# How the weighted expert tiles are written out to the `places` table in DRAM (GpSimd indirect DMA in the last layer's expert stage)

A Trainium2 kernel in raw Bass, reviewed for correctness before it was run.

## The reference

~~~python
import numpy as np
import jax
import jax.numpy as jnp
def _softmax(x, axis=-1):
    return jax.nn.softmax(x, axis=axis)
def _gelu(x):
    return jax.nn.gelu(x, approximate=True)
def _silu(x):
    return jax.nn.silu(x)
def _sigmoid(x):
    return jax.nn.sigmoid(x)
def _layernorm(x, axis=-1, eps=1e-05):
    m = jnp.mean(x, axis=axis, keepdims=True)
    v = jnp.var(x, axis=axis, keepdims=True)
    return (x - m) / jnp.sqrt(v + eps)
def _scatter_add(tgt, idx, src, axis=0):
    return tgt.at[idx].add(src)
def _segment_sum(src, seg, n):
    return jax.ops.segment_sum(src, seg, n)
kernel_name = 'mk_flamingo_gated_d2_seqx_r4_ef8174'
def setup_inputs(seed: int=0):
    np.random.seed(seed)
    _w = jnp.asarray
    def _rec_inputs():
        import jax
        import jax.numpy as jnp
        _rk = jax.random.key(seed)
        x = -0.0002928 + 1 * jax.random.normal(jax.random.fold_in(_rk, 1), (16, 112, 256), jnp.float32)
        _lenS = 112 - jax.random.randint(jax.random.fold_in(_rk, 7), (16,), 0, max(1, 112 // 4) + 1, jnp.int32)
        _lenS2 = 375 - jax.random.randint(jax.random.fold_in(_rk, 8), (16,), 0, max(1, 375 // 4) + 1, jnp.int32)
        _ctx_1024P = jax.random.normal(jax.random.fold_in(_rk, 11), (16, 16, 256), jnp.float32)
        _ctx_1024c = jax.random.dirichlet(jax.random.fold_in(_rk, 511), 0.3 * jnp.ones((16,), jnp.float32), (16, 375))
        _ctx_1024t = jnp.einsum('bsk,bkd->bsd', _ctx_1024c, _ctx_1024P)
        _ctx_1024t = _ctx_1024t * jax.lax.rsqrt(jnp.mean(jnp.square(_ctx_1024t)) + 1e-12) * 0.953939
        ctx_1024 = 4.13588e-05 + 0.999923 * (_ctx_1024t + 0.3 * jax.random.normal(jax.random.fold_in(_rk, 611), (16, 375, 256), jnp.float32))
        _g = jax.random.normal(jax.random.fold_in(_rk, 9001), (2, 2), jnp.float32)
        _g = jnp.sign(_g) * jnp.maximum(jnp.abs(_g), 1.0) + (_g == 0) * 1.0
        g_xattn = _g[0]
        g_ffn = _g[1]
        return (x, ctx_1024, g_xattn, g_ffn)
    x, ctx_1024, g_xattn, g_ffn = _rec_inputs()
    def _L0_xattn_setup():
        import jax, jax.numpy as jnp
        import numpy as np
        DIM = 256
        NUM_HEADS = 16
        DIM_HEAD = 64
        INNER = NUM_HEADS * DIM_HEAD
        SCALE = DIM_HEAD ** (-0.5)
        def _layernorm(x, gamma, beta, eps=1e-05):
            mu = jnp.mean(x, axis=-1, keepdims=True)
            var = jnp.mean(jnp.square(x - mu), axis=-1, keepdims=True)
            return (x - mu) * jax.lax.rsqrt(var + eps) * gamma + beta
        key = jax.random.key(seed)
        ks = jax.random.split(key, 8)
        B, SQ, SK = (2, 512, 1024)
        x = jax.random.normal(ks[0], (B, SQ, DIM), dtype=jnp.float32)
        context = jax.random.normal(ks[1], (B, SK, DIM), dtype=jnp.float32)
        ln_gamma = jnp.ones((DIM,), jnp.float32)
        ln_beta = jnp.zeros((DIM,), jnp.float32)
        w_q = jax.random.normal(ks[2], (DIM, INNER), dtype=jnp.float32) / np.sqrt(DIM)
        w_kv = jax.random.normal(ks[3], (DIM, 2 * INNER), dtype=jnp.float32) / np.sqrt(DIM)
        w_out = jax.random.normal(ks[4], (INNER, DIM), dtype=jnp.float32) / np.sqrt(INNER)
        b_out = jnp.zeros((DIM,), jnp.float32)
        gate = jnp.array([0.5], jnp.float32)
        return {'x': x, 'context': context, 'ln_gamma': ln_gamma, 'ln_beta': ln_beta, 'w_q': w_q, 'w_kv': w_kv, 'w_out': w_out, 'b_out': b_out, 'gate': gate}
    _L0_xattn_all = _L0_xattn_setup()
    _L0_xattn_in = {k: v for k, v in _L0_xattn_all.items() if k in ('ln_gamma', 'ln_beta', 'w_q', 'w_kv', 'w_out', 'b_out', 'gate')}
    del _L0_xattn_all
    def _L0_ffn_setup():
        import jax, jax.numpy as jnp
        import numpy as np
        B, N, D = (4, 512, 256)
        SPARSITY = 0.01
        key = jax.random.key(seed)
        k1, k2, k3 = jax.random.split(key, 3)
        x = jax.random.normal(k1, (B, N, D), dtype=jnp.float32)
        spatial = jax.random.normal(k2, (D, D), dtype=jnp.float32) * 0.02
        freq = jnp.fft.fft(spatial, axis=-1)
        k = int(D * SPARSITY)
        mag = jnp.abs(freq)
        kth = jax.lax.top_k(mag, k)[0][:, -1:]
        w_sparse = jnp.where(mag >= kth, freq, 0.0 + 0j)
        bias = jax.random.normal(k3, (D,), dtype=jnp.float32) * 0.01
        return {'x': x, 'w_freq_real': jnp.real(w_sparse).astype(jnp.float32), 'w_freq_imag': jnp.imag(w_sparse).astype(jnp.float32), 'bias': bias}
    _L0_ffn_all = _L0_ffn_setup()
    _L0_ffn_in = {k: v for k, v in _L0_ffn_all.items() if k in ('w_freq_real', 'w_freq_imag', 'bias')}
    del _L0_ffn_all
    def _L1_xattn_setup():
        import jax, jax.numpy as jnp
        import numpy as np
        B, S, D_IN, D_MODEL = (4, 512, 256, 256)
        key = jax.random.key(seed)
        ks = jax.random.split(key, 9)
        return {'q': jax.random.normal(ks[0], (B, S, D_IN), jnp.float32), 'k': jax.random.normal(ks[1], (B, S, D_IN), jnp.float32), 'v': jax.random.normal(ks[2], (B, S, D_IN), jnp.float32), 'Wq': jax.random.normal(ks[3], (D_IN, D_MODEL), jnp.float32) * 0.02, 'bq': jax.random.normal(ks[4], (D_MODEL,), jnp.float32) * 0.02, 'Wk': jax.random.normal(ks[5], (D_IN, D_MODEL), jnp.float32) * 0.02, 'bk': jax.random.normal(ks[6], (D_MODEL,), jnp.float32) * 0.02, 'Wv': jax.random.normal(ks[7], (D_IN, D_MODEL), jnp.float32) * 0.02, 'bv': jax.random.normal(ks[8], (D_MODEL,), jnp.float32) * 0.02}
    _L1_xattn_all = _L1_xattn_setup()
    _L1_xattn_in = {k: v for k, v in _L1_xattn_all.items() if k in ('Wq', 'bq', 'Wk', 'bk', 'Wv', 'bv')}
    del _L1_xattn_all
    def _L1_ffn_setup():
        import jax, jax.numpy as jnp
        import numpy as np
        ALPHA = 1.702
        LIMIT = 7.0
        EPS = 1e-05
        E = 16
        K = 4
        def _swiglu(h):
            x_glu = jnp.minimum(h[..., ::2], LIMIT)
            x_lin = jnp.clip(h[..., 1::2], LIMIT, LIMIT)
            return x_glu * jax.nn.sigmoid(ALPHA * x_glu) * (x_lin + 1.0)
        key = jax.random.key(seed)
        ks = jax.random.split(key, 7)
        B, T, H, I = (1, 512, 256, 256)
        x = jax.random.normal(ks[0], (B, T, H), jnp.float32)
        scale = jnp.ones((H,), jnp.float32)
        gate_w = jax.random.normal(ks[1], (E, H), jnp.float32) * 0.02
        gate_b = jnp.zeros((E,), jnp.float32)
        mlp1_w = jax.random.normal(ks[2], (E, 2 * I, H), jnp.float32) * 0.02
        mlp1_b = jax.random.normal(ks[3], (E, 2 * I), jnp.float32) * 0.02
        mlp2_w = jax.random.normal(ks[4], (E, H, I), jnp.float32) * 0.02
        mlp2_b = jax.random.normal(ks[5], (E, H), jnp.float32) * 0.02
        return dict(x=x, scale=scale, gate_w=gate_w, gate_b=gate_b, mlp1_w=mlp1_w, mlp1_b=mlp1_b, mlp2_w=mlp2_w, mlp2_b=mlp2_b)
    _L1_ffn_all = _L1_ffn_setup()
    _L1_ffn_in = {k: v for k, v in _L1_ffn_all.items() if k in ('scale', 'gate_w', 'gate_b', 'mlp1_w', 'mlp1_b', 'mlp2_w', 'mlp2_b')}
    del _L1_ffn_all
    return {'x': x, 'ctx_1024': ctx_1024, 'g_xattn': g_xattn, 'g_ffn': g_ffn, 'L0_xattn_ln_gamma': _L0_xattn_in['ln_gamma'], 'L0_xattn_ln_beta': _L0_xattn_in['ln_beta'], 'L0_xattn_w_q': _L0_xattn_in['w_q'], 'L0_xattn_w_kv': _L0_xattn_in['w_kv'], 'L0_xattn_w_out': _L0_xattn_in['w_out'], 'L0_xattn_b_out': _L0_xattn_in['b_out'], 'L0_xattn_gate': _L0_xattn_in['gate'], 'L0_ffn_w_freq_real': _L0_ffn_in['w_freq_real'], 'L0_ffn_w_freq_imag': _L0_ffn_in['w_freq_imag'], 'L0_ffn_bias': _L0_ffn_in['bias'], 'L1_xattn_Wq': _L1_xattn_in['Wq'], 'L1_xattn_bq': _L1_xattn_in['bq'], 'L1_xattn_Wk': _L1_xattn_in['Wk'], 'L1_xattn_bk': _L1_xattn_in['bk'], 'L1_xattn_Wv': _L1_xattn_in['Wv'], 'L1_xattn_bv': _L1_xattn_in['bv'], 'L1_ffn_scale': _L1_ffn_in['scale'], 'L1_ffn_gate_w': _L1_ffn_in['gate_w'], 'L1_ffn_gate_b': _L1_ffn_in['gate_b'], 'L1_ffn_mlp1_w': _L1_ffn_in['mlp1_w'], 'L1_ffn_mlp1_b': _L1_ffn_in['mlp1_b'], 'L1_ffn_mlp2_w': _L1_ffn_in['mlp2_w'], 'L1_ffn_mlp2_b': _L1_ffn_in['mlp2_b']}
def reference(x, ctx_1024, g_xattn, g_ffn, L0_xattn_ln_gamma, L0_xattn_ln_beta, L0_xattn_w_q, L0_xattn_w_kv, L0_xattn_w_out, L0_xattn_b_out, L0_xattn_gate, L0_ffn_w_freq_real, L0_ffn_w_freq_imag, L0_ffn_bias, L1_xattn_Wq, L1_xattn_bq, L1_xattn_Wk, L1_xattn_bk, L1_xattn_Wv, L1_xattn_bv, L1_ffn_scale, L1_ffn_gate_w, L1_ffn_gate_b, L1_ffn_mlp1_w, L1_ffn_mlp1_b, L1_ffn_mlp2_w, L1_ffn_mlp2_b):
    import jax
    import jax.numpy as jnp
    def _L0_xattn_ref(x, context, ln_gamma, ln_beta, w_q, w_kv, w_out, b_out, gate):
        import jax, jax.numpy as jnp
        import numpy as np
        DIM = 256
        NUM_HEADS = 16
        DIM_HEAD = 64
        INNER = NUM_HEADS * DIM_HEAD
        SCALE = DIM_HEAD ** (-0.5)
        def _layernorm(x, gamma, beta, eps=1e-05):
            mu = jnp.mean(x, axis=-1, keepdims=True)
            var = jnp.mean(jnp.square(x - mu), axis=-1, keepdims=True)
            return (x - mu) * jax.lax.rsqrt(var + eps) * gamma + beta
        B, SQ, _ = x.shape
        SK = context.shape[1]
        xn = _layernorm(x, ln_gamma, ln_beta)
        q = (xn @ w_q).reshape(B, SQ, NUM_HEADS, DIM_HEAD)
        kv = context @ w_kv
        k, v = jnp.split(kv, 2, axis=-1)
        k = k.reshape(B, SK, NUM_HEADS, DIM_HEAD)
        v = v.reshape(B, SK, NUM_HEADS, DIM_HEAD)
        scores = jnp.einsum('bqhd,bkhd->bhqk', q * SCALE, k)
        attn = jax.nn.softmax(scores, axis=-1)
        out = jnp.einsum('bhqk,bkhd->bqhd', attn, v).reshape(B, SQ, INNER)
        out = out @ w_out + b_out
        return out * jnp.tanh(gate[0])
    def _L0_ffn_ref(x, w_freq_real, w_freq_imag, bias):
        import jax, jax.numpy as jnp
        import numpy as np
        B, N, D = (4, 512, 256)
        SPARSITY = 0.01
        w = jax.lax.complex(w_freq_real, w_freq_imag)
        x_freq = jnp.fft.fft(x, axis=-1)
        y_freq = jnp.einsum('bnd,do->bno', x_freq, w)
        y = jnp.real(jnp.fft.ifft(y_freq, axis=-1))
        return y + bias
    def _L1_xattn_ref(q, k, v, Wq, bq, Wk, bk, Wv, bv):
        import jax, jax.numpy as jnp
        import numpy as np
        B, S, D_IN, D_MODEL = (4, 512, 256, 256)
        qp = jnp.einsum('bsd,de->bse', q, Wq) + bq
        kp = jnp.einsum('bsd,de->bse', k, Wk) + bk
        vp = jnp.einsum('bsd,de->bse', v, Wv) + bv
        scale = 1.0 / jnp.sqrt(jnp.asarray(kp.shape[-1], jnp.float32))
        logits = jnp.einsum('bqe,bke->bqk', qp, kp) * scale
        attn = jax.nn.softmax(logits, axis=-1)
        return jnp.einsum('bqk,bke->bqe', attn, vp)
    def _L1_ffn_ref(x, scale, gate_w, gate_b, mlp1_w, mlp1_b, mlp2_w, mlp2_b):
        import jax, jax.numpy as jnp
        import numpy as np
        ALPHA = 1.702
        LIMIT = 7.0
        EPS = 1e-05
        E = 16
        K = 4
        def _swiglu(h):
            x_glu = jnp.minimum(h[..., ::2], LIMIT)
            x_lin = jnp.clip(h[..., 1::2], LIMIT, LIMIT)
            return x_glu * jax.nn.sigmoid(ALPHA * x_glu) * (x_lin + 1.0)
        t = x * jax.lax.rsqrt(jnp.mean(x * x, axis=-1, keepdims=True) + EPS) * scale
        g = jnp.einsum('bth,eh->bte', t, gate_w) + gate_b
        vals, idx = jax.lax.top_k(g, K)
        w = jax.nn.softmax(vals, axis=-1)
        route = jnp.sum(jax.nn.one_hot(idx, E, dtype=t.dtype) * w[..., None], axis=-2)
        route_e = jnp.moveaxis(route, -1, 0)
        def step(acc, p):
            w1, b1, w2, b2, r = p
            h = jnp.einsum('bth,ih->bti', t, w1) + b1
            s = _swiglu(h)
            y = jnp.einsum('bti,hi->bth', s, w2) + b2
            return (acc + r[..., None] * y, None)
        acc, _ = jax.lax.scan(step, jnp.zeros_like(x), (mlp1_w, mlp1_b, mlp2_w, mlp2_b, route_e))
        return x + acc
    x = x + jnp.tanh(g_xattn[0]) * _L0_xattn_ref(_layernorm(x, axis=-1), ctx_1024, L0_xattn_ln_gamma, L0_xattn_ln_beta, L0_xattn_w_q, L0_xattn_w_kv, L0_xattn_w_out, L0_xattn_b_out, L0_xattn_gate)
    x = x + jnp.tanh(g_ffn[0]) * _L0_ffn_ref(_layernorm(x, axis=-1), L0_ffn_w_freq_real, L0_ffn_w_freq_imag, L0_ffn_bias)
    x = x + jnp.tanh(g_xattn[1]) * _L1_xattn_ref(_layernorm(x, axis=-1), ctx_1024, ctx_1024, L1_xattn_Wq, L1_xattn_bq, L1_xattn_Wk, L1_xattn_bk, L1_xattn_Wv, L1_xattn_bv)
    x = x + jnp.tanh(g_ffn[1]) * _L1_ffn_ref(_layernorm(x, axis=-1), L1_ffn_scale, L1_ffn_gate_w, L1_ffn_gate_b, L1_ffn_mlp1_w, L1_ffn_mlp1_b, L1_ffn_mlp2_w, L1_ffn_mlp2_b)
    return x
_drawn_inputs = setup_inputs
def setup_inputs(seed=0):
    import zlib
    import numpy as np
    out = dict(_drawn_inputs(seed))
    spreads = {'g_ffn': (-1.0, 0.2),
     'L0_xattn_ln_gamma': (1.0, 0.2),
     'L0_xattn_ln_beta': (0.0, 0.1),
     'L0_xattn_b_out': (0.0, 0.1),
     'L1_ffn_scale': (1.0, 0.2),
     'L1_ffn_gate_b': (0.0, 0.1)}
    factors = {'L1_xattn_bq': 25.011, 'L1_xattn_bk': 64.0, 'L1_ffn_mlp2_b': 2.745}
    for name, (base, spread) in spreads.items():
        noise = np.random.default_rng([zlib.crc32(name.encode()), seed]).standard_normal(out[name].shape)
        drawn = base * np.exp(spread * noise) if base else spread * noise
        out[name] = jnp.asarray(drawn.astype(out[name].dtype))
    for name, factor in factors.items():
        out[name] = (out[name] * factor).astype(out[name].dtype)
    return out
~~~

## The kernel before

This version passed the check below.

Parts that the change does not touch are left out, as marked.

~~~python
from contextlib import ExitStack
import numpy as np
import concourse.bass as bass
from concourse import mybir
F32 = mybir.dt.float32
F32R = mybir.dt.float32r
I32 = mybir.dt.int32
ALU = mybir.AluOpType
ACT = mybir.ActivationFunctionType
AX = mybir.AxisListType
B, TQ, D = 16, 112, 256
SK = 375
KT = D // 128
NH, DH = 16, 64
NP = NH // 2
INNER = NH * DH
KEYT, NKEY = 125, 3
SKE = SK + 1
NE, TOPK = 16, 4
HID = 256
HT = HID // 128
TILE = 128
REGION = B * TQ + TILE
LISTS = 256
NONE = NE * REGION // TILE
PLACE, WEIGHT = range(2)
PLACES = B * TQ * TOPK
PLANNED = (B - 3, B - 1)
SURE = [((b + 1) * TQ * TOPK - NE * (TILE - 1) + TILE - 1) // TILE for b in PLANNED]
N_A = SURE[0]
N_B = PLACES // TILE - N_A
N_P = NE
AB_WIDTH = 40
TILES = N_A + N_B + N_P
TILE_A, TILE_B, TILE_P = 0, N_A, N_A + N_B
B_FIRST = SURE[1] - SURE[0]
ORDER = (list(range(N_A + B_FIRST)) + [TILE_P + n for n in range(N_P)] + [TILE_B + n for n in range(B_FIRST, N_B)])
XB, YB = 6, 10
GROUP = 12
DEPTH = 6
TURN = (4, 5, 2, 6, 0, 1, 3, 7, 8, 9, 10, 11, 12, 13, 14, 15)
ON_KV = {0: 11, 1: 12, 2: 13, 3: 14, 4: 15, 5: 16, 7: 17, 9: 18, 11: 19, 13: 20, 15: 21}
ON_S = {6: 16, 8: 17, 10: 18, 12: 19, 14: 20}
S_USE = {n: i for i, n in enumerate(ON_S)}
S_AT = {at: n for n, at in ON_S.items()}
TILE_SLOTS = [at for at in range(22, 48) for _ in range(1 + int(at % 3 == 0))]
TILE_SLOTS += [48, 49, 50] + [at for at in range(51, 56) for _ in range(2)]
SLOT_TILES = {at: [k for k, a in enumerate(TILE_SLOTS) if a == at] for at in TILE_SLOTS}
EPS = 1e-5
ALPHA, LIMIT = 1.702, 7.0
class Event:
    def __init__(self, handle, per, unit=1):
        self.handle, self.per, self.unit = handle, per, unit
    def wait_ge(self, eng, step, k, shift=0):
        n = step.off + shift
        fixed = (self.per * n + k) * self.unit
        if step.reg is None:
            if fixed > 0:
                eng.wait_ge(self.handle, fixed)
# ... lines 60 to 63 left out
class Step:
# ... lines 65 to 71 left out
    def index(self):
        return self.off if self.reg is None else self.reg + self.off
class Chain:
    def __init__(self, eng, semaphore):
# ... lines 76 to 89 left out
PERIOD = 2 * NP
BATCH = [Step(None, b, b % 2) for b in range(B)]
def due(slot, at):
    b, rest = divmod(slot - at, PERIOD)
    return BATCH[b] if rest == 0 and 0 <= b < B else None
def also(slot, at, last):
    if slot == PERIOD * (B - 1) + last:
        return BATCH[B - 1]
    found = due(slot, at)
    return None if found is BATCH[B - 1] else found
def build(nc, x, ctx, g_xattn, g_ffn, ln_gamma, ln_beta, w_q, w_kv, w_out, b_out, gate, w_re, w_im,
          ffn_bias, Wq1, bq1, Wk1, bk1, Wv1, bv1, rms_scale, gate_w, gate_b, mlp1_w, mlp1_b, mlp2_w,
          mlp2_b, dft, out):
    top = ExitStack()
    with top:
        def sb(name, shape, dt=F32, scope=top):
            return scope.enter_context(nc.sbuf_tensor(name, shape, dt))
        def sem(name):
            return top.enter_context(nc.semaphore(name))
# ... lines 109 to 119 left out
        with ExitStack() as place:
            tile_bufs = {name: sb(name, [128, n, w], dt, place) for name, n, w, dt in (
                ("tT_hi", 2, 2 * D, F32R), ("tT_lo", 2, 2 * D, F32R), ("u", 2, D, F32), ("sg", 2, D, F32),
                ("s_f", 2, D, F32), ("ysb", YB, D, F32), ("xg", XB, D, F32),
                ("listed", TILE, 2, F32), ("owner_i", 1, 4 * AB_WIDTH + N_P, I32))}
        arena = sb("arena", [128, 8 * 1024])
# ... lines 126 to 133 left out
        entries = nc.dram_tensor("entries", (LISTS, TILE * 2), F32).ap()
        rows_by_expert = nc.dram_tensor("rows_by_expert", ((NONE + 1) * TILE, D), F32).ap()
        places = nc.dram_tensor("places", (PLACES + LISTS * TILE, D), F32).ap()
        b1_row = nc.dram_tensor("b1_row", (2 * NE, HID), F32).ap()
        base = nc.dram_tensor("base", (B * TQ, D), F32).ap()
# ... lines 139 to 150 left out
        def pair(name):
            return top.enter_context(nc.psum_tensor(name, [128, 2, 512], F32))
        banks = (pair("ps_kv"), pair("ps_s"), pair("ps_pt"), pair("ps_ot"))
        ROOMS = [(stage_w, n) for n in range(4)] + [(arena, n) for n in range(8)] + [(arena, n) for n in range(4)]
        WB = [banks[1][:, n, :] for n in range(2)]
# ... lines 156 to 193 left out
def program(nc, sb, event, sem, banks, ident, k_low, qx_lo, zeros, earlier, ones, seen, sel, tile_f, wkv, stage_w, tile_bufs,
# ... lines 195 to 199 left out
    with scope:
# ... lines 201 to 206 left out
        xnT = t("xnT", [128, KT, TQ])
        ctxT_hi, ctxT_lo, ctx_in = [None] * 2, [None] * 2, [None] * 3
        ctxT_hi[0] = t("ctxT_hi0", [128, KT, SKE], F32R)
        ctxT_lo[0] = t("ctxT_lo0", [128, KT, SKE], F32R)
# ... lines 211 to 253 left out
        GAMMA, BETA, BQ, BK, RMS = range(5)
# ... lines 255 to 281 left out
        e_tiles = t("e_tiles", [TQ, NE])
        done_by = t("done_by", [TQ, YB, 12])
        n_e, full, take, todo = (t(name, [TQ, NE]) for name in ("n_e", "full", "take", "todo"))
        span = t("span", [TQ, 2, NE])
# ... lines 286 to 289 left out
        first_i, first_p_i = t("first_i", [TQ, 1], I32), t("first_p_i", [TQ, 1], I32)
        done_i, pad_i = t("done_i", [TQ, YB], I32), t("pad_i", [TQ, NE], I32)
        place_i, plan_p = t("place_i", [128, TILES], I32), t("plan_p", [TQ, 1])
        weight = t("weight", [128, TILES])
# ... lines 294 to 296 left out
        KV = [ps_kv[:, n, :] for n in range(2)]
        OT = ps_ot[:, 0, :]
        TL = ps_ot[:, 1, :]
        w1, w2 = ([w_e[:, :, n + i, :, :] for i in range(2)] for n in (0, 2))
        xg, tT_hi, tT_lo, u, sg, s_f, ysb, listed = (
            tile_bufs[name] for name in ("xg", "tT_hi", "tT_lo", "u", "sg", "s_f", "ysb", "listed"))
        owner_i = tile_bufs["owner_i"][0:1, 0, :]
        T, H, Y = S, PT, OT
# ... lines 305 to 322 left out
        f_x = [sem(f"f_x{n}") for n in range(XB)]
        f_z = [sem(f"f_z{n}") for n in range(YB)]
        f_zb = [sem(f"f_zb{n}") for n in range(B)]
        f_out, c_sum = sem("f_out"), Count(sem("c_sum"))
# ... lines 327 to 369 left out
        PASSES = ((0, 0), (0, 1), (1, 0))
# ... lines 371 to 375 left out
        AT_S = [2 * p for p in range(NP)]
        AT_PT = [2 * p + 3 for p in range(NP)]
        AT_O = [2 * p + 4 for p in range(NP)]
        KV_AT = (("v", 1, 0), ("x", 0, -5), ("k", 2, 1), ("q", 0, -3), ("r", 0, 36), ("k", 7, 10),
# ... lines 380 to 382 left out
        KV_ONCE = [("w", 2 * n + half, B - 1, at) for n, at in ON_KV.items() for half in range(2)]
# ... lines 384 to 387 left out
        T_EARLY = {20: 0, 22: 1, 29: 6, 30: 8, 32: 9, 34: 10}
        T_LATE = {22: 2, 24: 3, 25: 4, 26: 5, 29: 7}
        AT_T0A = 19
        FIRST, LAST = AT_LN, PERIOD * (B - 1) + 56
        LAST_BODY = PERIOD * (B - 1)
        AT_ZEROS, AT_FILL, AT_BIAS = 5, 20, 24
        AT_SEND = (41, 42, 43, 44)
        ZERO = BATCH[0]
# ... lines 396 to 399 left out
        AT_PLAN = {PLANNED[0]: tuple(range(41, 51)), PLANNED[1]: (40, 41, 41, 42, 42, 43, 43, 44, 44, 45)}
        AT_LIST_P, AT_LIST = 46, {PLANNED[0]: 52, PLANNED[1]: 47}
        KV_ORDER = [(kind, n, step.off) for slot in range(FIRST, LAST) for step, kind, n in kv_groups(slot)]
        KV_USE = {use: i for i, use in enumerate(KV_ORDER)}
        KV_HI, KV_LO, ONLY_DVE = [0], [0], "enpol"
# ... lines 405 to 407 left out
        Q_MOVES, K_MOVES = 2 * 16, 2 * 16
# ... lines 409 to 414 left out
        TL_READ = {0: (0, 1), 1: (1, 1), 2: (1, 2), 3: (2, 2), 4: (3, 3), 5: (4, 4), 6: (5, 4),
# ... lines 416 to 421 left out
        ST_WK, ST_RE, ST_IM, ST_COS, ST_SIN, ST_NSIN, ST_A, ST_B = range(0, 8 * KT, KT)
        SETUP = (9, 10, 11, 12, 14, 15, 17)
        AT_GATES = 2
        AT_SPLIT = (-3, 1, -1, 3)
        AT_GW = 3 * KT
        FULL = [k for k in range(TILES) if ORDER[k] < TILE_P]
        PAD_AT = tuple(range(N_A - 4, N_A + 4))
        FULL_AT = {k: n for n, k in enumerate(FULL)}
        LISTED = [KV_LO[KV_USE["l", 0, b] + 1] for b in PLANNED]
        LISTED_P = KV_LO[KV_USE["p", 0, PLANNED[1]] + 1]
        OWNED = [KV_LO[KV_USE["o", 0, b] + 1] for b in PLANNED]
        BY_PE = (1, 4, 6, 9, 12)
        ADDS = ([b for b in range(B) if b not in BY_PE], BY_PE)
# ... lines 435 to 455 left out
        N_STAGE, N_W, N_VEC = 8 + HT, 6, 11
        @block.sync
        def _(eng):
# ... lines 459 to 504 left out
            STAGED = (((ST_WK, Wk1), (ST_A, Wq1)), ((ST_RE, w_re), (ST_COS, dft[0])),
# ... lines 506 to 560 left out
            for n in range(12, NE):
                wait_turned(eng, n - 8)
                load_expert(eng, n)
            for n in (10, 11):
                wait_turned(eng, n)
            for k in range(TILES):
                if k == XB:
                    store_base(B - 2)
                if k == 27:
                    store_base(B - 1)
                if k in (0, N_A):
                    eng.wait_ge(kv_dve, OWNED[plan_of(k)])
                    eng.wait_ge(f_sent_rows, 16 * TOPK * (PLANNED[plan_of(k)] + 1))
                if k == N_A + B_FIRST:
                    eng.wait_ge(f_zero, 16 * NE)
                c_turn.wait_ge(eng, k - XB + 1)
                start = eng.value_load(owner_i[0:1, start_of(k):start_of(k) + 1], min_val=0, max_val=NONE * TILE)
                eng.dma_start(xg[:, k % XB, :], rows_by_expert[bass.ds(start, TILE), :]).then_inc(f_x[k % XB], 16)
                if k in PAD_AT:
                    eng.wait_ge(s_pad, 1)
                    first = PAD_AT.index(k) * NE // len(PAD_AT)
                    for e in range(first, first + NE // len(PAD_AT)):
                        end = eng.value_load(pad_i[0:1, e:e + 1], min_val=0, max_val=NE * REGION - TILE)
                        eng.dma_start(rows_by_expert[bass.ds(end, TILE), :],
                                      rows_by_expert[NONE * TILE:(NONE + 1) * TILE, :]).then_inc(f_zero, 16)
            eng.wait_ge(f_base, 16 * B)
            eng.dma_start(base_sb[0:TQ, :, :], base.rearrange("(b t) d -> t b d", t=TQ)).then_inc(f_base_in, 16)
            eng.wait_ge(s_plan, 4)
            _, landed = nc.values_load_multi_w_load_instructions(
                done_i[0:1, :], engines=[mybir.EngineType.SP], min_val=16, max_val=16 * 12)
            for n in range(YB):
                eng.wait_ge(f_z[n], landed[n])
            for b in range(B):
                eng.dma_start(zb[0:TQ, b, :],
                              places[b * TQ * TOPK:(b + 1) * TQ * TOPK, :].rearrange("(t c) d -> t (c d)", c=TOPK)
                              ).then_inc(f_zb[b], 16)
            added = [0, 0]
            for b in range(B):
                n = int(b in ADDS[1])
                added[n] += 1
                c_add[n].wait_ge(eng, added[n])
                eng.dma_start(out[b, :, :], base_sb[0:TQ, b, :]).then_inc(f_out, 16)
            for n in range(YB):
                eng.wait_ge(f_z[n], 16 * len(range(n, TILES, YB)))
            eng.wait_ge(f_out, 16 * B)
        @block.gpsimd
        def _(eng):
            for n, c in ((GAMMA, ln_gamma), (BETA, ln_beta)):
                eng.dma_start(cols[:, n, :], c.rearrange("(k p) -> p k", p=128),
                              allow_slow_non_contiguous=True).then_inc(ld_ln, 16)
            for n, value in enumerate((-0.5, EPS, 1.5)):
                eng.memset(consts[:, n:n + 1], value)
            eng.memset(ident[:, :], 0.0).then_inc(s_ident, 1)
            eng.memset(earlier[:, :, :], 1.0).then_inc(s_zero, 1)
            eng.wait_ge(s_ident, 1)
            eng.affine_select(out=ident[:, :], in_=ident[:, :], compare_op=ALU.not_equal, fill=1.0,
                              base=0, pattern=[[-1, 128]], channel_multiplier=1).then_inc(s_ident, 1)
            eng.memset(ones[:, :], 1.0)
            eng.memset(b1_r[:, :].bitcast(F32), 0.0)
            eng.memset(sel[:, :].bitcast(F32), 0.0)
            eng.memset(before[:, :], 1.0)
            eng.memset(seen[:, :], 0.0)
            for c in range(TOPK):
                eng.memset(choice[:, c:c + 1], float(c))
            eng.iota(region_i[:, :], pattern=[[REGION, NE]], base=0, channel_multiplier=0)
            eng.iota(small_i[:, 0:NE], pattern=[[TILE, NE]], base=TILE, channel_multiplier=0)
            eng.iota(small_i[:, NE:2 * NE], pattern=[[REGION // TILE, NE]], base=0, channel_multiplier=0)
            eng.iota(small_i[:, 2 * NE:2 * NE + 1], pattern=[[0, 1]], base=0, channel_multiplier=1
                     ).then_inc(s_zero, 1)
            eng.wait_ge(s_zero, 2)
            eng.tensor_copy(region[:, :], region_i[:, :])
            eng.tensor_copy(steps[:, :], small_i[0:TQ, 0:NE])
            eng.tensor_copy(e_tiles[:, :], small_i[0:TQ, NE:2 * NE])
            eng.tensor_copy(tile_f[:, :], small_i[:, 2 * NE:2 * NE + 1])
            for n in range(YB):
                for j in range(12):
                    eng.memset(done_by[:, n, j:j + 1], float(n + YB * j))
            eng.affine_select(out=before[:, :], in_=before[:, :], compare_op=ALU.is_gt, fill=0.0,
                              base=0, pattern=[[1, TQ]], channel_multiplier=-1)
            eng.affine_select(out=earlier[:, :, :], in_=earlier[:, :, :], compare_op=ALU.is_gt, fill=0.0,
                              base=0, pattern=[[1, NE], [-1, NE]], channel_multiplier=0)
            for par in range(2):
                for k in range(KT):
                    for c in ctxT:
                        last = eng.memset(c[par][:, k, SK:SKE].bitcast(F32), 0.0)
            last.then_inc(s_zero, 1)
            def tail(g):
                tb = due(g, 21)
                if tb:
                    e_xb.done(eng.tensor_tensor(xb1[:, :], x1[:, :], rows[0:TQ, 1, :], ALU.add))
                tb = due(g, 22)
                if tb:
                    e_mv_t.wait_ge(eng, tb, 2)
                    e_rs_t.done(eng.tensor_tensor(ln_t[:, 9:10], ln_t[:, 8:9], consts[0:TQ, 0:1], ALU.pow))
                tb = due(g, 32)
                if tb:
                    e_n3.wait_ge(eng, tb, 1)
                    if tb.off:
                        eng.wait_ge(kv_dve, KV_LO[KV_USE["e", 0, tb.off - 1] + 1])
                    e_pool.done(eng.tensor_tensor(xm[:, :], n3[:, :],
                                                  gt[0:TQ, 6:7].broadcast_to([TQ, D]), ALU.mult))
                    e_pool.wait_ge(eng, tb, 1)
                    e_xb.done(eng.tensor_tensor(xm[:, :], xm[:, :], x3[:, :], ALU.add))
            def tail_end(g):
                tb = due(g, 19)
                if tb:
                    e_mv_t.wait_ge(eng, tb, 1)
                    e_rs_t.done(eng.tensor_tensor(ln_t[:, 9:10], ln_t[:, 8:9], consts[0:TQ, 0:1], ALU.pow))
                tb = due(g, 24)
                if tb:
                    e_xb.done(eng.tensor_tensor(xb2[:, :], x2[:, :], rows[0:TQ, 2, :], ALU.add))
                tb = due(g, 30)
                if tb:
                    e_mv_t.wait_ge(eng, tb, 3)
                    e_rs_t.done(eng.tensor_tensor(ln_t[:, 10:12], ln_t[:, 8:10],
                                                  consts[0:TQ, 0:1].broadcast_to([TQ, 2]), ALU.pow))
                tb = due(g, 34)
                if tb:
                    if tb.off:
                        eng.wait_ge(f_sent, 16 * TOPK * tb.off)
                        eng.wait_ge(f_sent_rows, 16 * TOPK * tb.off)
                    e_n.wait_ge(eng, tb, 3)
                    for c in range(TOPK):
                        eng.tensor_scalar(entry[:, c, PLACE:PLACE + 1], tile_f[0:TQ, :], float(TOPK),
                                          float(tb.off * TQ * TOPK + c), ALU.mult, ALU.add)
                    e_sent.done(eng.tensor_tensor(row[:, :], tn[:, :], row_rms[0:TQ, :], ALU.mult))
                tb = due(g, 38)
                if tb:
                    eng.wait_ge(kv_dve, KV_LO[use_of(tb, "r", 0) + 1])
                    e_seen.done(eng.tensor_tensor(seen[:, :], seen[:, :], mask[:, :], ALU.add))
                for c in range(TOPK):
                    tb = due(g, AT_SEND[c])
                    if tb:
                        e_at.wait_ge(eng, tb, 1)
                        e_sent.wait_ge(eng, tb, 1)
                        if tb.off == 0 and c == 0:
                            eng.wait_ge(f_filled, 16)
                        eng.indirect_dma_start(
                            entries.rearrange("n (t k) -> (n t) k", k=2),
                            bass.IndirectOffsetOnAxis(at[:, c:c + 1], 0), entry[:, c, :], None
                            ).then_inc(f_sent, 16)
                        eng.indirect_dma_start(
                            rows_by_expert[:, :], bass.IndirectOffsetOnAxis(at[:, c:c + 1], 0), row[:, :], None
                            ).then_inc(f_sent_rows, 16)
                if g == AT_ZEROS:
                    eng.memset(zeros, 0.0).then_inc(s_fill, 1)
                if g == AT_FILL:
                    eng.wait_ge(s_su, len(SETUP))
                    eng.memset(filler[:, :, :], 0.0)
                    eng.iota(filler_i[:, :], pattern=[[1, 2 * TILE]], base=PLACES, channel_multiplier=2 * TILE
                             ).then_inc(s_fill, 1)
                    eng.wait_ge(s_fill, 2)
                    eng.tensor_copy(filler[:, :, PLACE], filler_i[:, :]).then_inc(s_fill, 1)
            def tile(k):
                j = k - 6
                if 0 <= j < TILES:
                    n = ORDER[j]
                    eng.wait_ge(kv_dve, listed_by(j))
                    c_yb.wait_ge(eng, j + 1)
                    eng.indirect_dma_start(places[:, :], bass.IndirectOffsetOnAxis(place_i[:, n:n + 1], 0),
                                           ysb[:, j % YB, :], None).then_inc(f_z[j % YB], 16)
            def lists(g):
                if g == PERIOD * PLANNED[1] + AT_LIST_P:
                    eng.wait_ge(s_plan, 2)
                    eng.wait_ge(kv_pe, use_of(BATCH[PLANNED[0]], "l", 0) + 1)
                    eng.wait_ge(f_sent, 16 * TOPK * B)
                    eng.indirect_dma_start(listed[0:N_P, :, :].rearrange("p n k -> p (n k)"), None, entries[:, :],
                                           bass.IndirectOffsetOnAxis(first_p_i[0:N_P, :], 0)
                                           ).then_inc(f_list_p, 16)
                for which, tb in enumerate(BATCH[b] for b in PLANNED):
                    if g != PERIOD * tb.off + AT_LIST[tb.off]:
                        continue
                    wide = (N_A, N_B)[which]
                    eng.wait_ge(s_plan, (1, 3)[which])
                    if which:
                        eng.wait_ge(kv_pe, use_of(tb, "p", 0) + 1)
                    else:
                        wait_turned(eng, 11)
                    eng.wait_ge(f_sent, 16 * TOPK * (tb.off + 1))
                    eng.indirect_dma_start(listed[0:wide, :, :].rearrange("p n k -> p (n k)"), None, entries[:, :],
                                           bass.IndirectOffsetOnAxis(first_i[0:wide, :], 0)
                                           ).then_inc(f_list[which], 16)
            for g in range(FIRST, LAST):
                if g == AT_BIAS:
                    eng.wait_ge(ld_b1, 32)
                    eng.dma_start(b1_r[0:2 * NE, :], b1_row[:, :]).then_inc(f_bias, 16)
                nx = due(g, AT_LN)
                if nx:
                    e_mv_h.wait_ge(eng, nx, 1)
                    e_rs_h.done(eng.tensor_tensor(ln_h[:, 9:10], ln_h[:, 8:9], consts[0:TQ, 0:1], ALU.pow))
                for k in SLOT_TILES.get(g - LAST_BODY, ()):
                    tile(k)
                tail(g)
                for p in range(NP):
                    st = due(g, AT_S[p] + 1)
                    if st:
                        e_rinv.wait_ge(eng, st, p + 1)
                        e_prob.done(eng.tensor_tensor(
                            prob[0:TQ, p % 2, :, :], prob[0:TQ, p % 2, :, :],
                            rinv[:, 2 * p:2 * p + 2].unsqueeze(2).broadcast_to([TQ, 2, SK]), ALU.mult))
                if g == AT_XN:
                    eng.wait_ge(ld_ln, 32)
                    eng.tensor_scalar(cols[:, GAMMA, :], cols[:, GAMMA, :], -0.5, None, ALU.mult
                                      ).then_inc(s_gamma, 1)
                if g == AT_GATES:
                    eng.wait_ge(s_gates, 2)
                    for n, c in enumerate((5, 2, 1)):
                        eng.tensor_scalar(rows[:, n, :], rows[:, n, :], gt[:, c:c + 1], None, ALU.mult)
                    eng.tensor_scalar(cols[:, RMS, :], cols[:, RMS, :], -0.5, None, ALU.mult)
                    eng.tensor_scalar(row_rms[:, :], row_rms[:, :], -0.5, None, ALU.mult)
                    eng.tensor_scalar(gt[:, 6:7], gt[:, 3:4], -0.5, None, ALU.mult)
                    eng.tensor_scalar(cols[:, BQ, :], cols[:, BQ, :], scale_1, None, ALU.mult
                                      ).then_inc(s_rows, 1)
                    eng.wait_ge(s_rows, 1)
                nx = due(g, AT_XB0)
                if nx:
                    e_x.wait_ge(eng, nx, 1)
                    e_tl_dve.wait_ge(eng, nx, 1, -1)
                    e_xb0.done(eng.tensor_tensor(xb0[:, :], x_in[:, nx.par, :], rows[0:TQ, 0, :],
                                                 ALU.add))
                tail_end(g)
                for n, turn in ((1, 3), (3, 4)):
                    if g == AT_SPLIT[n]:
                        eng.wait_ge(s_wkv, turn)
                        eng.tensor_tensor(w_kv_part(wkv_lo, n), w_kv_part(w_kv_in, n),
                                          w_kv_part(wkv_hi, n).bitcast(F32), ALU.subtract
                                          ).then_inc(s_wkv_lo[n], 1)
                lists(g)
            for k in range(len(TILE_SLOTS), TILES + DEPTH):
                tile(k)
        @block.scalar
        def _(eng):
            for n in range(2):
                eng.dma_start(wq[:, :, n * 512:(n + 1) * 512],
                              w_q.rearrange("(k p) n -> p k n", p=128)[:, :, n * 512:(n + 1) * 512]
                              ).then_inc(ld_wq[n], 16)
            def split(n):
                eng.wait_ge(ld_wkv[n], 16)
                eng.activation(w_kv_part(wkv_hi, n), w_kv_part(w_kv_in, n), ACT.Copy).then_inc(s_wkv, 1)
            def projection(step, kind, n):
                if kind in ONLY_DVE:
                    return
                use = use_of(step, kind, n)
                bank = KV[use % 2]
                eng.wait_ge(kv_pe, use + 1)
                if kind == "x":
                    for k in range(KT):
                        ins = eng.activation(xnT[:, k, :], bank[:, k * TQ:(k + 1) * TQ], ACT.Identity,
                                             bias=cols[:, BETA, k:k + 1], scale=cols[:, GAMMA, k:k + 1])
                if kind == "r":
                    ins = eng.activation(rT[:, :], bank[0:NE, 0:TQ], ACT.Copy)
                if kind == "w":
                    if n == 2 * 1:
                        e_xb0.wait_ge(eng, BATCH[B - 1], 1)
                    ins = eng.activation(split_place(n // 2, n % 2, 0), bank[:, :], ACT.Copy)
                if kind == "c":
                    ins = eng.activation(ctxT_hi[step.par][:, n, 0:SK], bank[:, 0:SK], ACT.Copy)
                if kind == "q":
                    for head in range(2):
                        own = slice(64 * head, 64 * head + 64)
                        ins = eng.activation(
                            qx_hi[own, head, n * NP // 2:(n + 1) * NP // 2, :].rearrange("p a t -> p (a t)"),
                            bank[own, 0:NP // 2 * TQ], ACT.Copy, scale=scale_h)
                if kind == "k":
                    eng.activation(kx[:, n, 0, :], bank[:, 0:SKE], ACT.Copy)
                    ins = eng.activation(kx[0:64, n, 1, :], bank[64:128, 0:SKE], ACT.Copy)
                if kind == "v":
                    ins = eng.activation(v_hi[0:KEYT, n % NKEY, n // NKEY * 512:(n // NKEY + 1) * 512],
                                         bank[0:KEYT, :], ACT.Copy)
                ins.then_inc(kv_act, 1)
            def exponents(st, p):
                e_max.wait_ge(eng, st, p + 1)
                e_pt_pe.wait_ge(eng, st, p - 1)
                for half in range(2):
                    h = 2 * p + half
                    e_exp.done(eng.activation(prob[0:TQ, p % 2, half, :], S[0:TQ, half, 0:SK], ACT.Exp,
                                              bias=negmax[:, h:h + 1], accum_out=rowsum[:, h:h + 1]))
            def normed(tb, n):
                e_tl.wait_ge(eng, tb, n + 1)
                e_tl_act.done(eng.activation(nT[:, :, :].rearrange("p k t -> p (k t)"),
                                             TL[:, 0:KT * TQ], ACT.Copy, scale=-0.5))
            def tail(g):
                tb = due(g, 22)
                if tb:
                    normed(tb, 1)
                tb = due(g, 24)
                if tb:
                    normed(tb, 3)
                tb = due(g, 28)
                if tb:
                    e_bias1.wait_ge(eng, tb, 1)
                    e_tl_act.done(eng.activation(prob1[:, :], TL[0:TQ, 0:SK], ACT.Exp,
                                                 bias=sm1[:, 3:4], accum_out=sm1[:, 4:5]))
                tb = due(g, 29)
                if tb:
                    e_tl.wait_ge(eng, tb, 7)
                    e_tl_act.done(eng.activation(prob1T[:, :, :].rearrange("p k t -> p (k t)"),
                                                 TL[0:KEYT, 0:NKEY * TQ], ACT.Copy))
                tb = due(g, 30)
                if tb:
                    e_tl.wait_ge(eng, tb, 8)
                    e_tl_act.done(eng.activation(cT[:, :, :].rearrange("p k t -> p (k t)"),
                                                 TL[:, 0:KT * TQ], ACT.Copy))
            def tail_end(g):
                tb = due(g, 25)
                if tb:
                    e_tl.wait_ge(eng, tb, 5)
                    for k in range(KT):
                        last = eng.activation(qk_hi[:, k, :], TL[:, k * TQ:(k + 1) * TQ],
                                              ACT.Identity, bias=kbq[:, k:k + 1])
                    e_tl_act.done(last)
                tb = due(g, 31)
                if tb:
                    e_tl.wait_ge(eng, tb, 10)
                    for k in range(KT):
                        last = eng.activation(tT[:, k, :],
                                              TL[:, k * TQ:(k + 1) * TQ],
                                              ACT.Copy, scale=cols[:, RMS, k:k + 1])
                    e_tl_act.done(last)
                tb = due(g, 35)
                if tb:
                    e_gmax.wait_ge(eng, tb, 1)
                    e_gexp.done(eng.activation(rk[:, 1, :], gl[:, :], ACT.Exp, bias=rs[:, 0:1]))
            def tile(k):
# ... lines 885 to 893 left out
                if 0 <= j < TILES:
                    n = ORDER[j]
                    eng.wait_ge(kv_dve, listed_by(j))
                    c_y.wait_ge(eng, j + 1)
                    if j >= YB:
                        eng.wait_ge(f_z[j % YB], 16 * (j // YB))
                    c_yb.done(eng.activation(ysb[:, j % YB, :], Y[:, 0:D], ACT.Copy,
                                             scale=weight[:, n:n + 1]))
            for g in range(FIRST, LAST):
# ... lines 903 to 950 left out
        def _(eng):
            ch, ct = Chain(eng, s_ch), Chain(eng, s_ct)
            eng.memset(qx_lo[64:128, :, :, :].bitcast(F32), 0.0).then_inc(s_low, 1)
            def setup(n):
# ... lines 955 to 958 left out
                if n == 2:
                    eng.tensor_copy(nT[:, :, :], cols[:, BQ, :].unsqueeze(2).broadcast_to([128, KT, TQ]))
                    ins = eng.tensor_scalar(wqk[:, :, :].rearrange("p k n -> p (k n)"), TL[:, :],
                                            scale_1, None, ALU.mult)
                if n == 3:
                    eng.tensor_scalar(qbk[:, :], TL[:, 0:KT], scale_1, None, ALU.mult)
                    eng.tensor_copy(kbq[:, :], TL[:, KT:2 * KT])
                    for m in range(HT):
# ... lines 967 to 974 left out
                if n in (4, 5):
                    ins = eng.tensor_scalar(stage[:, at:at + KT, :].rearrange("p k n -> p (k n)"),
                                            TL[:, :], 1.0 / D, None, ALU.mult)
                if n == 6:
                    ins = eng.tensor_copy(fmix[:, :, :].rearrange("p k n -> p (k n)"), TL[:, :])
# ... lines 980 to 1066 left out
            def tail_first(g):
# ... lines 1068 to 1089 left out
                if tb:
# ... lines 1091 to 1097 left out
                    e_seen.wait_ge(eng, tb, 0)
                    e_mask.done(eng.tensor_scalar(mask[:, :], rk[:, 0, :], TOPK - 0.5, None, ALU.is_lt))
            def tail(g):
                tb = due(g, 20)
                if tb:
# ... lines 1103 to 1108 left out
                    stats(ct, x1[:, :], ln_t)
                    e_mv_t.done(eng.tensor_scalar(ln_t[:, 8:9], ln_t[:, 7:8], EPS, None, ALU.add))
                tb = due(g, 22)
                if tb:
# ... lines 1113 to 1117 left out
                    stats(ct, x2[:, :], ln_t)
                    e_mv_t.done(eng.tensor_scalar(ln_t[:, 8:9], ln_t[:, 7:8], EPS, None, ALU.add))
                tb = due(g, 29)
                if tb:
# ... lines 1122 to 1143 left out
            def tail_end(g):
# ... lines 1145 to 1162 left out
                if tb:
# ... lines 1164 to 1169 left out
                    stats(ct, x3[:, :], ln_t)
                    eng.tensor_scalar(ln_t[:, 8:9], ln_t[:, 7:8], EPS, None, ALU.add)
                    e_mv_t.done(eng.tensor_scalar(ln_t[:, 9:10], ln_t[:, 7:8], 1.0 + EPS, EPS * EPS,
                                                  ALU.mult, ALU.add))
# ... lines 1174 to 1206 left out
            def make_plan(tb, n):
# ... lines 1208 to 1217 left out
                if n == 1 and not early:
# ... lines 1219 to 1225 left out
                    ct.wait_ge()
                    ct(eng.tensor_scalar(plan_p[:, :], sums[:, 0:1], float(TILE), None, ALU.mult))
                    eng.tensor_copy(first_p_i[:, :], sums[:, 0:1]).then_inc(s_plan, 1)
                if n == 3:
# ... lines 1230 to 1251 left out
                if n == 7:
                    ct(eng.tensor_scalar(plan[:, 0:1], sums[:, 1:2], NE - 1.0, None, ALU.min))
                    ct(eng.tensor_scalar(sums[:, 2:3], sums[:, 1:2], NE - 0.5, NONE - float(SURE[1] - N_A),
                                         ALU.is_ge, ALU.mult))
# ... lines 1256 to 1268 left out
                if n == 9 and not early:
                    ct(eng.tensor_scalar(sums[:, 0:1], span[:, 1, NE - 1:NE], float(N_A + N_P),
                                         float(N_A + B_FIRST + N_P), ALU.add, ALU.max))
                    ct.wait_ge()
                    ct(eng.tensor_tensor(done_by[:, :, :], sums[:, 0:1].unsqueeze(2).broadcast_to([TQ, YB, 12]),
                                         done_by[:, :, :], ALU.is_gt))
                    ct.wait_ge()
                    ct(eng.tensor_reduce(span[:, 0, 0:YB], done_by[:, :, :], AX.X, ALU.add))
                    ct.wait_ge()
                    eng.tensor_scalar(done_i[:, :], span[:, 0, 0:YB], 16.0, None, ALU.mult).then_inc(s_plan, 1)
            def tile(k):
                x, s, own = turns(k)
# ... lines 1281 to 1285 left out
                if 0 <= j < TILES:
                    c_s.wait_ge(eng, j - 1)
                    c_h.wait_ge(eng, j + 1)
                    c_u.done(eng.tensor_scalar(u[:, j % 2, :], H[:, j % 2, 0:HID], LIMIT, None, ALU.min))
                j = k - 2
                if 0 <= j < TILES:
# ... lines 1292 to 1709 left out
_INS = ["x", "ctx_1024", "g_xattn", "g_ffn", "L0_xattn_ln_gamma", "L0_xattn_ln_beta", "L0_xattn_w_q",
# ... lines 1711 to 1714 left out
def kernel(**inputs):
# ... lines 1716 to 1719 left out
    def give(name, a):
        a = np.ascontiguousarray(a)
        arrays[name] = a
        args.append(nc.dram_tensor(name, a.shape, mybir.dt.from_np(a.dtype), kind="ExternalInput").ap())
    for name in _INS:
        give(f"in_{name}", inputs[name])
    jk = (np.arange(D)[:, None] * np.arange(D)[None, :]) % D
    angle = 2.0 * np.pi * jk / D
    give("dft", np.stack([np.cos(angle), np.sin(angle), -np.sin(angle)]).astype(np.float32))
    out = nc.dram_tensor("out_0", (B, TQ, D), F32, kind="ExternalOutput").ap()
# ... lines 1730 to 1733 left out
~~~

## The change

In the last layer each tile of 128 routed rows goes through its expert, is scaled by the routing weight into `ysb`, and is scattered by row index into the DRAM table `places`. The sync engine later reads that table back as `zb`, and the four choices of each token are added to `base_sb`. This version issues the scatter with `compute_op=ALU.add`, so the DMA adds each row to what its place holds instead of overwriting it. The index lists, rings and semaphores stay as they were.

~~~diff
--- before.py
+++ after.py
@@ -717,9 +717,9 @@
                     n = ORDER[j]
                     eng.wait_ge(kv_dve, listed_by(j))
                     c_yb.wait_ge(eng, j + 1)
                     eng.indirect_dma_start(places[:, :], bass.IndirectOffsetOnAxis(place_i[:, n:n + 1], 0),
-                                           ysb[:, j % YB, :], None).then_inc(f_z[j % YB], 16)
+                                           ysb[:, j % YB, :], None, compute_op=ALU.add).then_inc(f_z[j % YB], 16)
             def lists(g):
                 if g == PERIOD * PLANNED[1] + AT_LIST_P:
                     eng.wait_ge(s_plan, 2)
                     eng.wait_ge(kv_pe, use_of(BATCH[PLANNED[0]], "l", 0) + 1)
~~~

## The check

The check is the build for the chip, then a run in the instruction-level simulator with its race detector on. The run must end, and the outputs must be finite and agree with the reference within bounds. The ways it can end:

A. it passes
B. a data race: two accesses to the same memory (SBUF, PSUM or DRAM) that nothing orders, a PSUM bank conflict among them
C. a semaphore race: a wait that different increments can meet, or an increment or clear that is not ordered with a wait and can change what the wait sees
D. deadlock or hang: instructions wait on each other for ever, whether the build finds the cycle, the simulator stops, or the run times out
E. NaN or inf turns up in an output or on the way
F. wrong values: finite, but they differ from the reference by more than the check allows
G. a read of memory that was never written or still holds another tile's data, or an access out of bounds
H. the build refuses the kernel: no space, an operand or instruction that the hardware rules do not allow, or a check of the builder such as low-precision accumulation
I. the chip stops the program with an error

## The review, before the run

The change turns one write into a read-modify-write. The first question is therefore what `places` holds when a tile lands, and the second is whether two accumulates can meet on one row.

**Contents of `places` (least trusted).** It is declared as `nc.dram_tensor("places", (PLACES + LISTS * TILE, D), F32)` with no kind and no data. In the code shown it has one writer, the scatter in the GpSimd `tile(k)`, and one reader, the `zb[0:TQ, b, :]` load on sync. With the plain scatter this sufficed, because each of the 16·112·4 = 7168 real places was written before it was read.

An accumulate reads the destination first, so every row now needs a defined starting value. None is given:
- The zero writes under `f_zero` go to `rows_by_expert[bass.ds(end, TILE), :]`.
- The filler built at `AT_FILL` holds list entries, not rows of `places`.
- Before the scatter, `tile(k)` waits only on `eng.wait_ge(kv_dve, listed_by(j))` and `c_yb.wait_ge(eng, j + 1)`. No wait could order a clear of `places` ahead of it, so a hidden clear is unlikely too.

The simulator fills unwritten memory with NaN. Tile 0 therefore computes NaN + y for its 128 rows, and the same happens to all 72 tiles. The `zb` load carries NaN for every token, and adding it to `base_sb` makes all of `out` NaN. If DRAM happened to start at zero, the result would be right.

**Two accumulates on one row.** The Trainium skill's page "DMA: Bandwidth & Descriptors" says a repeated index in one accumulating DMA loses addends, and that overlapping accumulates lose updates.
- Real places are `TOPK*t + b*TQ*TOPK + c`, unique for each token and choice.
- Filler places are `PLACES + 256*p + i` with p < 128 and i < 256. They are 32768 distinct values, equal to `LISTS * TILE`.
- For tiles without an owner, N_A = 34, SURE[1] = 41 and N_B = 22, so at most 15 tiles are spare. The term `NONE - float(SURE[1] - N_A)` appears to move them to separate lists from 240 on, below 256.
- A partial tile uses the list after the expert's full ones. REGION is 1920, or 15 lists, which covers 14 full tiles plus one.

No row should be hit twice, so the accumulate adds no overlap that the overwrite lacked.

**Early read-back.** Sync waits `f_z[n] >= landed[n]` before loading `zb`. Tiles beyond that count should write only filler rows at or above 7168, while the load covers rows below 7168. This is unchanged.

**Semaphore counts.** TILES = 34 + 22 + 16 = 72 and YB = 10. Slots 0 and 1 get 8 DMAs and the others get 7, each adding 16. The last wait is `16 * len(range(n, TILES, YB))`, which agrees. The increment is still 16, so neither a hang nor a new semaphore race follows.

**Reuse of `ysb`.** ScalarE waits `eng.wait_ge(f_z[j % YB], 16 * (j // YB))` before it rewrites a slot. Completion of the accumulate implies that its source was read. Safe.

**Build rules.** An accumulating DMA must be issued from GpSimd, and this one is. Source and destination are both F32, so nothing is cast. A row has 256 elements. The largest index is 39935, inside the table and exact in fp32. PSUM is not touched.

**Numerics.** With a zero start, one fp32 add per row would be exact. The trouble is only the starting value.

**How it shows.** The cause is a read of memory never written. A DMA that adds to a NaN-filled destination most likely runs, and the NaN is what gets reported, in the stored rows or in the output. A direct complaint about the uninitialised read is the nearest alternative.

Chances: A 6%, B 5%, C 1%, D 1%, E 57%, F 5%, G 20%, H 4%, I 1%.

Forecast: E

## The result

The version produced NaN or inf.

~~~text
NonfiniteError: places has 114688 nan elements, 100%
~~~

## Why

**The fault.** The scatter in the GpSimd `tile(k)` now ends `ysb[:, j % YB, :], None, compute_op=ALU.add).then_inc(f_z[j % YB], 16)`. With an add, each row's new value is what `places` already holds plus the row of `ysb`.

The table is declared as `places = nc.dram_tensor("places", (PLACES + LISTS * TILE, D), F32).ap()`, with no input data. In the code shown nothing writes it except this scatter. The simulator fills unwritten memory with NaN, so the first add to any row computes NaN + y, and the row stays NaN. The plain write did not need a starting value, because it replaced the row.

**How the message comes about.** The size in it fits one access. Sync loads `places[b * TQ * TOPK:(b + 1) * TQ * TOPK, :]`, which is 112 · 4 = 448 rows of 256 elements, or 114688 elements. A tile's scatter covers 128 rows, or 32768 elements, and 114688 is 3.5 of those. The check therefore spoke at a `zb` load, not at an accumulate. By then the waits `eng.wait_ge(f_z[n], landed[n])` on sync had been passed, so the accumulates that those counts cover had finished without a complaint.

"100%" also fits. Every row of that block started as NaN, and a sum with NaN is NaN whatever finite value is added. Nothing needs to be wrong with the index lists, and the version before, with the same lists, passed.

**The smallest repair.** Remove `compute_op=ALU.add` from that call. That gives back the version before, which passed the check; no other run of a repair is shown. It is a cure and does not merely silence the check. Each token and choice has its own place, `TOPK*t + b*TQ*TOPK + c`, so one write per row is all the algorithm asks for, and the sum over the four choices is taken after the `zb` load.

The other repair is to keep the add and clear at least the first 7168 rows of `places` with zeros, with a semaphore that the first scatter waits on. That is not run. It would add 7168 · 256 · 4 bytes of DRAM writes, about 7.3 MB, and gain nothing if every real place is hit once.

**What has nothing to do with it.** The `f_z` increments are still 16. The ring of `YB` slots, `c_yb`, `place_i`, the filler entries and the `f_zero` writes, which go to `rows_by_expert`, are all unchanged.

**What the evidence does not settle.** The message does not name the batch, though b = 0 comes first in code order. Nor does it show whether another fault would appear in a run with a cleared table.

## On a chip

Very likely harm: the Trainium skill's page "DMA: Bandwidth & Descriptors" says that an accumulate reads its destination and writes it later, so each row would come out as the leftover DRAM content plus the right value. Nothing shown says what a fresh DRAM tensor holds on a chip; zeros would hide the fault, and leftover rows of an earlier run would give wrong values, and nothing shown suggests that the DMA would report an error.

## The review in hindsight

The review was right, in cause and in letter. The deciding step was to ask what the destination holds once a write becomes a read-modify-write: "every row now needs a defined starting value. None is given". It then ruled out the two writers that could be mistaken for a clear, the `f_zero` writes and the `AT_FILL` filler, and took the scatter's own waits as a sign that a hidden clear was unlikely. That last argument is weaker than it looks: an earlier wait on the GpSimd queue, or one behind `kv_dve`, could also order a clear ahead of the scatter.

It also split E from G correctly by expecting the accumulate to run and the NaN to be reported afterwards, "in the stored rows or in the output". One step more was available. The `zb` load is the first read of `places` by anything but the accumulates, and it moves 448 · 256 = 114688 elements. That would have pointed to the load as a likely place for the check to speak, before the sums and `out` are reached.

## What to carry to other kernels

When a DMA changes from overwrite to accumulate, look for the line that gives its destination a starting value, and for the semaphore that orders that line before the first accumulate. A scratch DRAM tensor that was only ever overwritten usually has neither. Compare the element count in a tool message with the size of each access to the buffer: it can show which access was checked, and that may come well after the one that did the damage.
